# A change to a kernel

A Trainium2 kernel in raw Bass. Each change is traced through the code before it is run; then its result is given, and at the end why.

## The inputs

From the reference program:

~~~python
kernel_name = 'mk_vit_tower_d2_tok_img768_r4_24424e'
~~~

The reference program's inputs, by name, type and shape:

~~~text
x: float32 [64, 3, 64, 64]
L0_tok_ln_gamma: float32 [3840]
L0_tok_ln_beta: float32 [3840]
L0_tok_w: float32 [3840, 192]
L0_tok_b: float32 [192]
L0_attn_w_qkv: float32 [192, 576]
L0_attn_b_qkv: float32 [576]
L0_attn_scale: float32 [12]
L0_attn_w_proj: float32 [192, 192]
L0_attn_b_proj: float32 [192]
L0_ffn_gumbel_weights: float32 [3]
L0_ffn_n1l_g: float32 [192]
L0_ffn_n1l_b: float32 [192]
L0_ffn_n1s_g: float32 [192]
L0_ffn_n1s_b: float32 [192]
L0_ffn_w_qkv: float32 [192, 576]
L0_ffn_w_proj: float32 [192, 192]
L0_ffn_b_proj: float32 [192]
L0_ffn_n2l_g: float32 [192]
L0_ffn_n2l_b: float32 [192]
L0_ffn_n2s_g: float32 [192]
L0_ffn_n2s_b: float32 [192]
L0_ffn_w_fc1: float32 [192, 768]
L0_ffn_b_fc1: float32 [768]
L0_ffn_w_fc2: float32 [768, 192]
L0_ffn_b_fc2: float32 [192]
L1_attn_W_attn: float32 [576, 192]
L1_attn_W_out: float32 [192, 192]
L1_attn_lambda_q1: float32 [8]
L1_attn_lambda_k1: float32 [8]
L1_attn_lambda_q2: float32 [8]
L1_attn_lambda_k2: float32 [8]
L1_ffn_Wg: float32 [192, 4]
L1_ffn_bg: float32 [4]
L1_ffn_We: float32 [4, 192, 8]
L1_ffn_be: float32 [4, 8]
L1_ffn_W1: float32 [4, 8, 192, 768]
L1_ffn_b1: float32 [4, 8, 768]
L1_ffn_W2: float32 [4, 8, 768, 192]
L1_ffn_b2: float32 [4, 8, 192]
~~~

## The kernel

This version passes the check below. Parts that the changes do not touch are left out, as marked.

~~~python
from contextlib import ExitStack
import numpy as np
import concourse.bass as bass
from concourse import mybir
from concourse.alu_op_type import AluOpType as ALU
ACT = mybir.ActivationFunctionType
F32 = mybir.dt.float32
U32 = mybir.dt.uint32
I32 = mybir.dt.int32
F16 = mybir.dt.float16
AX_X = mybir.AxisListType.X
P = 128
B, NCH, IMG, PATCH = 64, 3, 64, 16
SIDE = IMG // PATCH
NTOK = SIDE * SIDE
TOK = B * NTOK
T = TOK // P
TB = P // NTOK
D = 192
HC = D // 2
H, HH, HD = 12, 6, 16
QUAD = 32
QB = QUAD // NTOK
QH = QUAD // HD
HALF = TOK // 2
IB = B // 2
HID = 768
MC = HID // P
NSH = 5
NF = NCH * ((PATCH + 2) ** 2 - 4)
FC, FP = 8, P
SQ = 32
NPATCH = PATCH * PATCH * NSH * NCH
KEEP = (D, D // 2, D // 3)
G, E, KG, KE = 4, 8, 2, 4
NE = G * E
EPS_LN, EPS_GATE = 1e-5, 1e-6
LAMBDA_INIT = 0.8 - 0.6 * float(np.exp(-0.3 * 12))
KSEL = KG * KE
SLOTS = TOK
W2N = MC * D + MC
AHEAD = 4
STAGE = 2
REST = D - P
W1N = HID + MC // 2 * P
ROWN = D + NE
MAXT = KSEL * T + NE
GROUPS = ((0, 4), (4, 8))
NEG = -1.0e30
def tower_order():
    return [
# ... lines 52 to 60 left out
        ("front", "B", (1, 0)), ("av", "B", (0, 5)), ("ln", "M", 0), ("V", "B", 1), ("put", "M", 0), ("xT", "M", 0), ("back", "B", (1, 0)),
        ("lambda", "D", 0), ("front", "B", (1, 1)), ("back", "B", (1, 1)), ("fc1", "M", (0, 0, 3)), ("av", "B", (1, 0)), ("fc1", "M", (0, 1, 3)),
        ("av", "B", (1, 1)), ("fc2", "M", 0), ("fc2", "M", 1), ("ffn", "M", 0), ("ffn", "M", 1), ("fc2", "M", 2), ("ffn", "M", 2), ("fc2", "M", 3),
        ("av", "B", (1, 2)), ("ffn", "M", 3), ("av", "B", (1, 3)), ("ln", "D", 0), ("av", "B", (1, 4)), ("put", "D", 0), ("av", "B", (1, 5)),
        ("ln", "M", 1), ("put", "M", 1), ("xT", "D", 0), ("heads_in", "D", 0), ("xT", "M", 1), ("heads_in", "D", 1), ("fc1", "M", (1, 0, 2)),
        ("scores", "D", 0), ("probs", "D", 0), ("fc1", "M", (1, 0, 1)), ("heads_in", "D", 2), ("fc1", "M", (1, 0, 0)), ("scores", "D", 1),
        ("fc1", "M", (1, 1, 2)), ("heads_out", "D", 0), ("scores", "D", 2), ("heads_in", "D", 3), ("heads_add", "D", 0), ("fc1", "M", (1, 1, 1)),
        ("probs", "D", 1), ("probs", "D", 2), ("fc1", "M", (1, 1, 0)), ("scores", "D", 3), ("fc2", "M", 4), ("fc2", "M", 5), ("fc2", "M", 6),
        ("fc2", "M", 7), ("ffn", "M", 4), ("ffn", "M", 5), ("heads_out", "D", 1), ("heads_out", "D", 2), ("ffn", "M", 6), ("ffn", "M", 7),
        ("ln", "D", 1), ("probs", "D", 3), ("put", "D", 1), ("heads_add", "D", 1), ("heads_add", "D", 2), ("xT", "D", 1), ("heads_in", "D", 4),
        ("scores", "D", 4), ("heads_out", "D", 3), ("probs", "D", 4), ("heads_add", "D", 3), ("ln", "R", 0), ("heads_in", "D", 5), ("scores", "D", 5),
        ("heads_in", "D", 6), ("heads_in", "D", 7), ("heads_out", "D", 4), ("norm", "R", 0), ("scores", "D", 6), ("probs", "D", 5),
        ("scores", "D", 7), ("heads_out", "D", 5), ("probs", "D", 6), ("heads_add", "D", 4), ("heads_out", "D", 6), ("probs", "D", 7),
        ("heads_add", "D", 5), ("gates", "R", 0), ("heads_out", "D", 7), ("heads_add", "D", 6), ("heads_add", "D", 7), ("ln", "R", 1),
        ("begin", "R", 0), ("norm", "R", 1), ("gates", "R", 1), ("slots", "R", 0), ("slots", "R", 1), ("counts", "R", 0), ("begin", "R", 1),
        ("table", "R", 0),
    ]
def pixel_layout():
    order = [(c, i, j) for c in range(NCH) for i in range(-1, PATCH + 1) for j in range(-1, PATCH + 1)
             if not (i in (-1, PATCH) and j in (-1, PATCH))]
    moves = [(0, 0), (0, -1), (0, 1), (-1, 0), (1, 0)]
    rows = np.full((NSH, FC * FP), -1, np.int64)
    for f, (c, i, j) in enumerate(order):
        for v, (di, dj) in enumerate(moves):
            pi, pj = i - di, j - dj
            if 0 <= pi < PATCH and 0 <= pj < PATCH:
                rows[v, f] = (pi * PATCH + pj) * NSH * NCH + v * NCH + c
    return order, rows
def attended(n, s):
    return tuple(4 * n + s - d if 0 <= s - d < 4 else None for d in range(3))
def repeat(ap, axis, n):
    ap = ap.unsqueeze(axis)
    shape = list(ap.shape)
    shape[axis] = n
    return ap.broadcast_to(shape)
def vit_tower(nc, a, out):
    ctx = ExitStack()
    with ctx:
        def sb(name, shape, dtype=F32):
            return ctx.enter_context(nc.sbuf_tensor(name, shape, dtype))
        normed_rows = nc.dram_tensor("normed_rows", (TOK + P, ROWN), F32, kind="Internal").ap()
        sems = {}
        def sem(name):
            if name not in sems:
                sems[name] = ctx.enter_context(nc.semaphore(name))
            return sems[name]
# ... lines 107 to 130 left out
        weights["D"] = sb("wqkvD", [HC, 2, 3 * D])
        wout = {L: sb(f"wout{L}", [HC, 2, D]) for L in "ABS"}
        wout["D"] = sb("woutD", [P, 2, D])
# ... lines 134 to 165 left out
        V = v_space[:, 0:T * D].rearrange("p (t d) -> p t d", t=T)
        xT = sb("xT", [HC, 2, TOK])
# ... lines 168 to 182 left out
        def view(parts, n):
            v = arena[0:parts, at[0]:at[0] + n]
            at[0] += n
            return v
# ... lines 187 to 251 left out
        def gview(which, part):
            return gparts[which, part]
        bank = [ctx.enter_context(nc.psum_tensor(f"bank{i}", [P, 512], F32)) for i in range(8)]
        full = [sem(f"bank{i}_full") for i in range(8)]
        free = [sem(f"bank{i}_free") for i in range(8)]
        uses, used = {}, [0] * 8
        turn, by_turn = {}, []
        def use(b, *key):
            uses[key] = (b, used[b])
            used[b] += 1
        def claim(*key):
            b, k = uses[key]
            if k:
                nc.tensor.wait_ge(free[b], k)
            return bank[b]
        def filled(eng, *key):
            b, k = uses[key]
            eng.wait_ge(full[b], k + 1)
            return bank[b]
        def was_read(eng, *key):
            b, k = uses[key]
            eng.wait_ge(free[b], k + 1)
        def full_of(*key):
            return full[uses[key][0]]
        def free_of(*key):
            return free[uses[key][0]]
        ORDER = tower_order()
        def plan(step, L, n):
            if step == "tok" and n == 0:
                for t in range(T):
                    use(t, "tok", t)
            elif step == "xT":
                for k in range(2):
                    use(k, L, "xT", n, k)
            elif step == "qk":
                half, f = n
                for o in (f, 2 + f):
                    use(2 + o // 2, L, "qk", half, o)
            elif step == "V":
                for t in range(4 * n, 4 * n + 4):
# ... lines 292 to 306 left out
                use(7, "bias")
            elif step == "fc1":
                half, part, i = n
                for m in range(3 * part, 3 * part + 3):
                    use(m % 3, "fc1", i, m)
            elif step == "fc2":
                use(n % 3, "fc2", n)
            elif step == "heads_in":
                use(4 + n % 2, L, "qk", n)
                use(6, L, "V", n)
            elif step == "heads_out":
                use(7, L, "oT", n)
                use(3, L, "proj", n)
            elif step == "norm":
                for q in range(*GROUPS[n]):
                    use(q % 2, "R", "xT", q)
                use(2, "logit", n)
            elif step == "slots":
                use(2, "place", n)
# ... lines 326 to 338 left out
        def load(eng, lot, dst, src):
            lots[lot] = lots.get(lot, 0) + 16
            eng.dma_start(dst, src).then_inc(sem(f"in_{lot}"), 16)
        LOT = {"fold": 16, "const": 16 * 4, "late": 16 * 6, "A": 16 * 2, "B": 16 * 2, "D": 16 * 2, "mlp": 16 * 2, "small": 16 * 10, "tokb": 16,
               "route": 16 * 2}
        def loaded(eng, lot):
            eng.wait_ge(sem(f"in_{lot}"), LOT[lot])
        halves = "(k p) n -> p k n"
        def load_expert(eng, u, e):
            one = bass.ds(e, 1)
            eng.dma_start(mo_w1[u], a["moe_w1"][one].rearrange("o p n -> p (o n)")).then_inc(sem(f"in_expert{u}"), 16)
            eng.dma_start(mo_w2[u], a["moe_w2"][one].rearrange("o p n -> p (o n)")).then_inc(sem(f"in_expert{u}"), 16)
        def expert_start(eng, e, least):
            return eng.value_load(starts[0:1, bass.ds(e, 1)], min_val=least, max_val=MAXT)
# ... lines 353 to 399 left out
        COL = {"bqkA": 0, "n1l": 4, "n1s": 8, "n2l": 12, "n2s": 16, "scaleA": 20, "bvA": 22}
        @block.gpsimd
        def _(pool):
            step = [0]
            def link(ins):
                step[0] += 1
                ins.then_inc(sem("pool_step"), 1)
                pool.wait_ge(sem("pool_step"), step[0])
            nc.gpsimd.memset(ones[:], 1.0).then_inc(sem("ones_set"), 1)
            nc.gpsimd.memset(minus_half[:], -0.5).then_inc(sem("ones_set"), 1)
            pool.wait_ge(sem("ones_set"), 2)
            tt = nc.gpsimd.tensor_tensor
            def fold_sums():
                loaded(pool, "fold")
                nc.gpsimd.tensor_copy(cnt_wide[:], repeat(cnt, 2, SQ)).then_inc(sem("cnt_widened"), 1)
                for c in range(FC):
                    pool.wait_ge(sem("weff"), c + 1)
                    ins = tt(out=foldsum, in0=foldsum, in1=weff[:, c, 0:D], op=ALU.add) if c else nc.gpsimd.tensor_copy(foldsum, weff[:, c, 0:D])
                    if c < FC - 1:
                        link(ins)
                ins.then_inc(sem("fold_summed"), 1)
            def tok_rstd(n):
                s = slice(4 * n, 4 * n + 4)
                pool.wait_ge(sem("tokvar"), n + 1)
                nc.gpsimd.tensor_tensor(out=tokst[:, s, 3:4].rearrange("p t o -> p (t o)"), in0=tokst[:, s, 2:3].rearrange("p t o -> p (t o)"), in1=minus_half[:, s],
                                        op=ALU.pow).then_inc(sem("tokrstd"), 1)
# ... lines 426 to 431 left out
                def times(dst, src, g, p0, p1):
                    link(nc.gpsimd.tensor_scalar(out=dst, in0=src, scalar1=gum[p0:p1, g:g + 1], scalar2=None, op0=ALU.mult))
# ... lines 434 to 438 left out
                    for c0, c1, g in ((0, KEEP[2], 4), (KEEP[2], KEEP[1], 3), (KEEP[1], D, 0)):
                        times(bias[L + "S"][:, c0:c1], bias[L][:, c0:c1], g, 0, P)
                for i in range(3):
                    nc.gpsimd.tensor_scalar(out=w2s[i][:], in0=w2[:, :, 0:KEEP[i]], scalar1=gum[:, i:i + 1], scalar2=None, op0=ALU.mult).then_inc(sem("small_weights"), 1)
            ln = [0]
            def ln_rstd(L, n):
                s = slice(*GROUPS[n])
                ln[0] += 1
                pool.wait_ge(sem("ln_stats"), ln[0])
                link(nc.gpsimd.tensor_scalar(out=rstd[:, s], in0=mv[:, s, 1:2].rearrange("p t o -> p (t o)"), scalar1=EPS_LN, scalar2=None, op0=ALU.add))
                nc.gpsimd.tensor_tensor(out=rstd[:, s], in0=rstd[:, s], in1=minus_half[:, s], op=ALU.pow).then_inc(sem("ln_rstd"), 1)
            def clear_values():
                for t in range(T):
                    filled(pool, "tok", t)
                for n in range(2):
                    nc.gpsimd.memset(spread_v[n], 0.0).then_inc(sem("values_clear"), 1)
            def add_bias(L, n):
                if n == 0:
                    loaded(pool, "small")
                if L == "A":
                    pool.wait_ge(sem("bias_made"), 1)
                by = bias[L + "S"] if L in "BM" and n else bias[L]
                res = h if L == "A" else z
                for t in range(4 * n, 4 * n + 4):
                    pool.wait_ge(sem(f"normed_{L}"), t + 1)
                    nc.gpsimd.tensor_tensor(out=res[:, t, :], in0=res[:, t, :], in1=by[:], op=ALU.add).then_inc(sem(f"biased_{L}"), 1)
            def weigh(t):
                pool.wait_ge(sem("D_probs"), t + 1)
                was_read(pool, "D", "V", t)
                if t >= 2:
                    pool.wait_ge(full_of("D", "oT", t - 2), uses["D", "oT", t - 2][1] + 1)
                p = peff[t % 2].rearrange("p (a b) -> p b a", a=H)
                v = V[:, t, :].rearrange("p (b x) -> p b x", x=HD)
                nc.gpsimd.tensor_tensor(out=prodV[t % 2].rearrange("p (b a x) -> p b a x", a=H, x=HD), in0=repeat(p, 3, HD), in1=repeat(v, 2, H), op=ALU.mult).then_inc(sem("D_weighed"), 1)
            def zero_rows():
                was_read(pool, "fc2", T - 1)
                nc.gpsimd.memset(padrow, 0.0).then_inc(sem("pad_ready"), 1)
# ... lines 476 to 510 left out
            pool.wait_ge(sem("table_built"), 1)
            pool.wait_ge(sem("rows_stored"), 16 * (len(GROUPS) + 1))
            for n in range(4):
                if n:
# ... lines 515 to 547 left out
        def _(act):
            for c in range(FC):
                act.wait_ge(sem(f"in_pixels{c}"), 16)
                nc.scalar.activation(xsq[:, c], xf[:, c], ACT.Square).then_inc(sem("squares"), 1)
            act.wait_ge(sem("square_sums"), 1)
            nc.scalar.activation(square_rows[:], bank[T - 1][:, 256:512], ACT.Copy).then_inc(sem("square_rows"), 1)
            AFFINE = {"A": None, "B": (COL["n1l"], COL["n1s"]), "M": (COL["n2l"], COL["n2s"]), "D": None}
            def transposed(L, n):
                for k in range(2):
                    ps = filled(act, L, "xT", n, k)
                    dst = xT[:, k, n * HALF:(n + 1) * HALF]
                    if AFFINE[L]:
                        c = AFFINE[L][n] + k
                        ins = nc.scalar.activation(dst, ps[0:HC, :], ACT.Identity, scale=cols_sb[:, c:c + 1], bias=cols_sb[:, c + 2:c + 3])
                    else:
                        ins = nc.scalar.activation(dst, ps[0:HC, :], ACT.Copy)
                    ins.then_inc(free_of(L, "xT", n, k), 1)
            def transposed_rows(t0, t1):
                for t in range(t0, t1):
                    ps = filled(act, "R", "xT", t)
                    nc.scalar.activation(xT[:, :, t * P:(t + 1) * P], ps[0:HC, 0:2 * P].rearrange("p (k x) -> p k x", k=2), ACT.Copy).then_inc(free_of("R", "xT", t), 1)
            def gate_exps(g):
                act.wait_ge(sem("gate_shifted"), 2 * g + 1)
                nc.scalar.activation(gview("E", "d"), gview("E", "d"), ACT.Exp).then_inc(sem("gate_exp"), 1)
                act.wait_ge(sem("gate_shifted"), 2 * g + 2)
                nc.scalar.activation(gview("G", "d"), gview("G", "d"), ACT.Exp).then_inc(sem("gate_exp"), 1)
            def number_rows(t0, t1):
                for t in range(t0, t1):
                    act.wait_ge(sem("row_hot"), t + 1)
                    hot = row_hot[:, t, :, :].rearrange("p x k -> p (x k)")
                    nc.scalar.activation(hot, hot, ACT.Copy, scale=less_tok[:, t:t + 1]).then_inc(sem("row_numbers"), 1)
            def sums_begin(t0, t1):
                ps = filled(act, "cT", t0)
                nc.scalar.activation(cT[:, t0:t1, :].rearrange("p t x -> p (t x)"), ps[0:NE, 0:(t1 - t0) * P], ACT.Copy).then_inc(free_of("cT", t0), 1)
                for t in range(t0, t1, 2):
                    ps = filled(act, "y0", t)
                    nc.scalar.activation(y[:, t:t + 2, :].rearrange("p t d -> p (t d)"), ps[:, 0:2 * D], ACT.Copy).then_inc(free_of("y0", t), 1)
            def store_qk(L, n, f):
                for o in (f, 2 + f):
                    ps = filled(act, L, "qk", n, o)
                    if L == "A":
                        ins = nc.scalar.activation(qk[n][:, o, :], ps[0:HC, :], ACT.Identity, bias=cols_sb[:, COL["bqkA"] + o:COL["bqkA"] + o + 1])
                    else:
                        ins = nc.scalar.activation(qk[n][:, o, :], ps[0:HC, :], ACT.Copy)
                    ins.then_inc(free_of(L, "qk", n, o), 1)
            def store_v(L, n):
                for t in range(4 * n, 4 * n + 4):
                    ps = filled(act, L, "V", t)
                    v = ps[:, 0:D].rearrange("p (h q x) -> p h q x", q=2, x=HD)
                    if L == "A" and t == 4 * n:
                        act.wait_ge(sem("values_clear"), n + 1)
                    nc.scalar.activation(spread_v[n][:, t - 4 * n, :, 0, 0:HD], v[:, :, 0, :], ACT.Copy)
                    nc.scalar.activation(spread_v[n][:, t - 4 * n, :, 1, HD:2 * HD], v[:, :, 1, :], ACT.Copy).then_inc(free_of(L, "V", t), 1)
            def exps(L, n, f):
                if L == "A":
                    act.wait_ge(sem("A_shifted"), 2 * n + f + 1)
                else:
                    was_read(act, L, "score", n, f)
                p = prob[n][:, f, :]
                nc.scalar.activation(p, p, ACT.Exp, scale={"A": 1.0, "B": HD ** -0.5}[L]).then_inc(sem(f"{L}_exp"), 1)
            def attend(L, n, s):
                _, q, _ = attended(n, s)
                if q is not None:
                    ps = filled(act, L, "oT", q)
                    k = turn[L, q]
                    if k >= 2:
                        act.wait_ge(full_of(*by_turn[k - 2][:1], "proj", by_turn[k - 2][1]), uses[by_turn[k - 2][0], "proj", by_turn[k - 2][1]][1] + 1)
                    nc.scalar.activation(oT[:, k % 2, :, :].rearrange("p k x -> p (k x)"), ps[0:HC, 0:2 * P], ACT.Copy).then_inc(free_of(L, "oT", q), 1)
            def widen_bias():
                c = COL["bvA"]
                for k in range(2):
                    nc.scalar.activation(value_bias[:, k, :], ones[0:HC, :], ACT.Copy, scale=cols_sb[:, c + k:c + k + 1]).then_inc(sem("bias_wide"), 1)
            def hidden(n, part, i):
                for m in range(3 * part, 3 * part + 3):
                    ps = filled(act, "fc1", i, m)
                    nc.scalar.activation(hT[i][:, m, :], ps[:, :], ACT.Gelu, bias=b1_sb[:, m:m + 1]).then_inc(free_of("fc1", i, m), 1)
            def store_qv(t):
                ps = filled(act, "D", "qk", t)
                nc.scalar.activation(qD[:, t, :], ps[:, 0:D], ACT.Copy).then_inc(sem("D_queries"), 1)
                ps = filled(act, "D", "V", t)
                nc.scalar.activation(V[:, t, :], ps[:, 0:D], ACT.Copy).then_inc(free_of("D", "V", t), 1)
            def head_exps(t):
                act.wait_ge(sem("D_shifted"), t + 1)
                nc.scalar.activation(scD[t % 3], scD[t % 3], ACT.Exp, scale=(HD // 2) ** -0.5).then_inc(sem("D_exp"), 1)
            def store_heads(q):
                ps = filled(act, "D", "oT", q)
                if q >= 2:
                    act.wait_ge(full_of("D", "proj", q - 2), uses["D", "proj", q - 2][1] + 1)
                nc.scalar.activation(oT_heads[:, q % 2, :, :].rearrange("p k x -> p (k x)"), ps[:, 0:2 * P], ACT.Copy).then_inc(free_of("D", "oT", q), 1)
            loaded(act, "small")
            act.wait_ge(sem("ones_set"), 2)
# ... lines 639 to 672 left out
            def expert(e, first, end):
                u = e % AHEAD
                if e and e + AHEAD - 1 < NE:
                    act.wait_ge(full[0], first + moe_base[0])
                    load_expert(act, (u + AHEAD - 1) % AHEAD, e + AHEAD - 1)
                b1 = mo_w2[u][:, MC * D:W2N]
                act.wait_ge(sem(f"in_expert{u}"), 32 * (e // AHEAD + 1))
                with act.Fori(first, end) as i:
                    act.wait_ge(full[0], i + moe_base[0])
                    for m in range(MC):
                        act.wait_ge(full[2 + m], i + (moe_base[2 + m] + 1))
                        nc.scalar.activation(mo_hT[:, m, :], bank[2 + m][:, 0:P], ACT.Gelu, bias=b1[:, m:m + 1]).then_inc(free[2 + m], 1)
            act.wait_ge(sem("table_ready"), 1)
            first, end = expert_start(act, 0, 0), expert_start(act, 1, 1)
# ... lines 687 to 691 left out
        def _(dve):
            step = [0]
            def link(ins):
                step[0] += 1
                ins.then_inc(sem("dve_step"), 1)
                dve.wait_ge(sem("dve_step"), step[0])
            tt, ts, stt = nc.vector.tensor_tensor, nc.vector.tensor_scalar, nc.vector.scalar_tensor_tensor
            loaded(dve, "fold")
            nc.vector.tensor_copy(weff[:, :, D:D + 1], cnt.unsqueeze(2)).then_inc(sem("means_column"), 1)
            for c in range(FC):
                dve.wait_ge(sem(f"in_filters{c}"), 16)
                ins = ts(out=weff[:, c, 0:D], in0=w5[:, c, 0, :], scalar1=gamma5[:, 0, c:c + 1], scalar2=None, op0=ALU.mult)
                for v in range(NSH):
                    if v:
                        ins = stt(out=weff[:, c, 0:D], in0=w5[:, c, v, :], scalar=gamma5[:, v, c:c + 1], in1=weff[:, c, 0:D], op0=ALU.mult, op1=ALU.add)
                    step[0] += v < NSH - 1
                    ins.then_inc(sem("weff" if v == NSH - 1 else "dve_step"), 1)
                    if c or v:
                        dve.wait_ge(sem("beta_step"), c * NSH + v)
# ... lines 711 to 714 left out
                    if v < NSH - 1:
                        dve.wait_ge(sem("dve_step"), step[0])
            loaded(dve, "const")
            def tokenize(n):
# ... lines 719 to 733 left out
                for t in range(4 * n, 4 * n + 5):
                    if t < 4 * n + 4:
                        ps = bank[uses["tok", t][0]]
                        stt(out=tmpt[:, t % 2, :], in0=colsum[:], scalar=tokst[:, t, 0:1], in1=ps[:, 0:D], op0=ALU.mult, op1=ALU.subtract).then_inc(free_of("tok", t), 1)
                    if t > 4 * n:
                        q = t - 1
                        was_read(dve, "tok", q)
                        link(stt(out=h[:, q, :], in0=tmpt[:, q % 2, :], scalar=tokst[:, q, 3:4], in1=cbias[:], op0=ALU.mult, op1=ALU.add))
            ln = {}
            def ln_stats(L, n):
                src = h if L == "R" else STREAMS[L][0]
                t0, t1 = GROUPS[n]
                if L == "z":
                    was_read(dve, "A", "proj", 4 * n + 3)
                elif L == "B":
                    dve.wait_ge(sem("normed_z"), 4 * n + 4)
                elif L == "M":
                    was_read(dve, "B", "proj", 4 * n + 3)
                elif L == "R":
                    for t in range(t0, t1):
                        was_read(dve, "D", "proj", t)
                for t in range(t0, t1):
                    ins = nc.vector.bn_stats(out=stats[:, t, :], in_=src[:, t, :])
                link(ins)
                for t in range(t0, t1):
                    ins = nc.vector.bn_aggr(out=mv[:, t, :], in_=stats[:, t, :])
                ins.then_inc(sem("ln_stats"), 1)
                ln[L, n] = len(ln) + 1
            STREAMS = {"A": (h, xn), "z": (h, z), "B": (z, xn), "M": (z, xn), "D": (h, xn)}
            def layernorm(L, n):
                src, dst = STREAMS[L]
                dve.wait_ge(sem("ln_rstd"), ln[L, n])
                for t in range(4 * n, 4 * n + 4):
                    ts(out=dst[:, t, :], in0=src[:, t, :], scalar1=mv[:, t, 0:1], scalar2=rstd[:, t:t + 1],
                       op0=ALU.subtract, op1=ALU.mult).then_inc(sem(f"normed_{L}"), 1)
            def spread(L, n, f):
                was_read(dve, L, "qk", n, f)
                for hh in range(QH):
                    ins = ts(out=qbd[2 * n + f][:, :, hh, :], in0=qk[n][:, f, :].rearrange("p (b i) -> p b i", i=NTOK),
                             scalar1=headmask[:, hh:hh + 1], scalar2=None, op0=ALU.mult)
                ins.then_inc(sem(f"{L}_spread"), 1)
            def softmax_front(L, n, f):
                ps = filled(dve, L, "score", n, f)
                sc = ps[0:HC, :].rearrange("p (b j) -> p b j", j=NTOK)
                p = prob[n][:, f, :].rearrange("p (b j) -> p b j", j=NTOK)
                if L == "A":
                    stt(out=p, in0=sc, scalar=cols_sb[:, COL["scaleA"] + f:COL["scaleA"] + f + 1], in1=repeat(selfmask[:], 1, IB), op0=ALU.mult, op1=ALU.add).then_inc(free_of(L, "score", n, f), 1)
                    was_read(dve, L, "score", n, f)
                    sc = p
                link(nc.vector.reduce_max(smx[:, f, :], sc, AX_X))
                tt(out=p, in0=sc, in1=repeat(smx[:, f, :], 2, NTOK), op=ALU.subtract).then_inc(sem("A_shifted") if L == "A" else free_of(L, "score", n, f), 1)
            def softmax_back(L, n, f):
                p = prob[n][:, f, :].rearrange("p (b j) -> p b j", j=NTOK)
                dve.wait_ge(sem(f"{L}_exp"), 2 * n + f + 1)
                link(nc.vector.reduce_sum(ssum[:, f, :], p, AX_X))
                link(nc.vector.reciprocal(srec[:, f, :], ssum[:, f, :]))
                tt(out=p, in0=p, in1=repeat(srec[:, f, :], 2, NTOK), op=ALU.mult).then_inc(sem(f"{L}_probs"), 1)
            def attend(L, n, s):
                res = {"A": h, "B": z}[L]
                t, _, p = attended(n, s)
                if t is not None:
                    ps = filled(dve, L, "PT", t)
                    k = turn[L, t]
                    if k >= 3:
                        dve.wait_ge(full_of(*by_turn[k - 3][:1], "oT", by_turn[k - 3][1]), uses[by_turn[k - 3][0], "oT", by_turn[k - 3][1]][1] + 1)
                    src = ps[:, 0:D].rearrange("p (h i) -> p h i", i=NTOK)
                    tt(out=ptbd[k % 3], in0=repeat(src, 2, TB),
                       in1=repeat(repeat(blockmask[:], 1, H), 3, NTOK), op=ALU.mult).then_inc(free_of(L, "PT", t), 1)
                if p is not None:
                    dve.wait_ge(sem(f"biased_{L}"), p + 1)
                    ps = filled(dve, L, "proj", p)
                    tt(out=res[:, p, :], in0=ps[:, 0:D], in1=res[:, p, :], op=ALU.add).then_inc(free_of(L, "proj", p), 1)
            def add_ffn(t):
                dve.wait_ge(sem("biased_M"), t + 1)
                ps = filled(dve, "fc2", t)
                tt(out=z[:, t, :], in0=ps[:, 0:D], in1=z[:, t, :], op=ALU.add).then_inc(free_of("fc2", t), 1)
                was_read(dve, "fc2", t)
                link(tt(out=h[:, t, :], in0=z[:, t, :], in1=h[:, t, :], op=ALU.add))
# ... lines 812 to 826 left out
            def choose_top(which, lg, R, n, k):
                a4 = cmpa[:, 0:R * n * n].rearrange("p (r a b) -> p r a b", a=n, b=n)
                other, own = repeat(lg, 2, n), repeat(lg, 3, n)
                chosen, d, mx = gview(which, "sel"), gview(which, "d"), gview(which, "mx")
                link(nc.vector.reduce_max(mx, lg, AX_X))
                tt(out=d, in0=lg, in1=repeat(mx, 2, n), op=ALU.subtract).then_inc(sem("gate_shifted"), 1)
                link(tt(out=a4, in0=other, in1=own, op=ALU.subtract))
                least = tri[:].rearrange("p (a b) -> p a b", b=E)[:, 0:n, 0:n]
                link(tt(out=a4, in0=a4, in1=repeat(least, 1, R), op=ALU.is_ge))
                link(nc.vector.reduce_sum(chosen, a4, AX_X))
                link(ts(out=chosen, in0=chosen, scalar1=float(k), scalar2=None, op0=ALU.is_lt))
            def top_gates(which, R, n, order):
                chosen, d, mx = gview(which, "sel"), gview(which, "d"), gview(which, "mx")
                dve.wait_ge(sem("gate_exp"), order)
                link(tt(out=d, in0=d, in1=chosen, op=ALU.mult))
                link(nc.vector.reduce_sum(mx, d, AX_X))
                link(nc.vector.reciprocal(mx, mx))
                link(tt(out=d, in0=d, in1=repeat(mx, 2, n), op=ALU.mult))
                link(stt(out=d, in0=d, scalar=EPS_GATE, in1=d, op0=ALU.is_ge, op1=ALU.mult))
            def normalize_rows(n):
                dve.wait_ge(sem("ln_rstd"), ln["R", n])
                for t in range(*GROUPS[n]):
                    ts(out=xrow[:, t, 0:D], in0=h[:, t, :], scalar1=mv[:, t, 0:1], scalar2=rstd[:, t:t + 1],
                       op0=ALU.subtract, op1=ALU.mult).then_inc(sem("normed_R"), 1)
            def gates(g, t0, t1):
                R = t1 - t0
# ... lines 853 to 874 left out
            def slots(g, t0, t1):
                R = t1 - t0
# ... lines 877 to 890 left out
            def rows_hot(t0, t1):
                for t in range(t0, t1):
                    tt(out=row_hot[:, t, :, :], in0=iota_wide[:], in1=repeat(picks_rows[:, t, :], 1, P), op=ALU.is_equal).then_inc(sem("row_hot"), 1)
            def choose(t0, t1):
                for t in range(t0, t1):
                    ins = nc.vector.max(out=top8[:, t, :], in_=key[:, t, :])
                link(ins)
                link(ts(out=slots_u[:, t0:t1, :], in0=top8[:, t0:t1, :], scalar1=1.0, scalar2=None, op0=ALU.subtract))
# ... lines 899 to 947 left out
            def head_probs(q):
                sc, mx = scD[q % 3], mxD[q % 3]
                sc3 = sc.rearrange("p (s x) -> p s x", x=H)
                dve.wait_ge(sem("D_exp"), q + 1)
                link(nc.vector.reduce_sum(mx, sc3, AX_X))
                link(nc.vector.reciprocal(mx, mx))
                link(tt(out=mx, in0=mx, in1=headfac[:].rearrange("p s h -> p (s h)"), op=ALU.mult))
                link(tt(out=sc3, in0=sc3, in1=repeat(mx, 2, H), op=ALU.mult))
                if q >= 2:
                    dve.wait_ge(sem("D_weighed"), q - 1)
                tt(out=peff[q % 2], in0=sc[:, 0:H * H], in1=sc[:, H * H:2 * H * H], op=ALU.add).then_inc(sem("D_probs"), 1)
            def add_heads(q):
                ps = filled(dve, "D", "proj", q)
                tt(out=h[:, q, :], in0=ps[:, 0:D], in1=h[:, q, :], op=ALU.add).then_inc(free_of("D", "proj", q), 1)
# ... lines 962 to 1012 left out
            def stage_rows(i):
                dve.wait_ge(sem("rows_in"), i * 16 + 16)
                dve.wait_ge(full[1], i + moe_base[1])
                nc.vector.tensor_copy(mo_gates[:, bass.ds(i % 4 * NE, NE)], mo_stage[:, bass.ds(i % STAGE * ROWN + D, NE)])
                nc.vector.tensor_copy(mo_x[:, D:2 * P], mo_stage[:, bass.ds(i % STAGE * ROWN + P, REST)])
                nc.vector.tensor_copy(mo_x[:, 0:D], mo_stage[:, bass.ds(i % STAGE * ROWN, D)]).then_inc(sem("rows_staged"), 1)
            def take_columns(i):
                dve.wait_ge(full[1], i + (moe_base[1] + 1))
                nc.vector.tensor_copy(mo_xT.rearrange("p k t -> p (k t)"), bank[1][:, 0:2 * P]).then_inc(free[1], 1)
            dve.wait_ge(sem("table_ready"), 1)
            stage_rows(0)
            take_columns(0)
            stage_rows(1)
            with dve.Fori(0, NE) as e:
                first = dve.value_load(starts[0:1, bass.ds(e, 1)], min_val=0, max_val=MAXT - 1)
                end = dve.value_load(starts[0:1, bass.ds(e + 1, 1)], min_val=1, max_val=MAXT)
                with dve.Fori(first, end) as i:
# ... lines 1030 to 1036 left out
                    dve.wait_ge(full[0], summing)
                    ts(out=mo_new[:, bass.ds(new, D)], in0=bank[0][:, 0:D], scalar1=mo_gates[:, bass.ds(gate, 1)], scalar2=None, op0=ALU.mult).then_inc(free[0], 1)
                    dve.sem_inc(sem("scaling"), 1)
                    dve.wait_ge(sem("result_free"), added)
# ... lines 1041 to 1045 left out
        def _(pe):
            mm = nc.tensor.matmul
            pe.wait_ge(sem("ones_set"), 2)
            def tokenize():
                pe.wait_ge(sem("means_column"), 1)
                def tokens(c, t0, t1):
                    for t in range(t0, t1):
                        ps = claim("tok", t) if c == 0 else bank[t]
                        mm(ps[:, 0:D + 1], xf[:, c, t * P:(t + 1) * P], weff[:, c, :], start=(c == 0), stop=(c == FC - 1))
                def squares(c):
                    pe.wait_ge(sem("squares"), c + 1)
                    for q in range(4):
                        ins = mm(bank[T - 1][q * SQ:(q + 1) * SQ, 256:512], cnt_wide[:, c, :], xsq[:, c, q * (TOK // 4):(q + 1) * (TOK // 4)],
                                 start=False, stop=(c == FC - 1), skip_group_check=True)
                    return ins
                def square_columns(t0, t1):
                    for t in range(t0, t1):
                        q, at = t // 2 * SQ, t % 2 * P
                        mm(bank[t][:, D + 1:D + 2], square_rows[q:q + 1, at:at + P], ones[q:q + 1, 0:1], start=False, stop=True, skip_group_check=True).then_inc(full_of("tok", t), 1)
                pe.wait_ge(sem("cnt_widened"), 1)
                for c in range(FC - 1):
# ... lines 1067 to 1080 left out
                pe.wait_ge(sem("square_rows"), 1)
                square_columns(0, T // 2)
                tokens(c, T // 2, T)
                square_columns(T // 2, T)
                loaded(pe, "const")
            def transposes(L, n):
                for k in range(2):
                    ps = claim(L, "xT", n, k)
                    for j in range(4):
                        t = 4 * n + j
                        if k == 0:
                            pe.wait_ge(sem(f"normed_{L}"), t + 1)
                        ins = nc.tensor.transpose(ps[0:HC, j * P:(j + 1) * P], xn[:, t, k * HC:(k + 1) * HC], ident[:])
                    ins.then_inc(full_of(L, "xT", n, k), 1)
            def queries_keys(L, n, f):
                W = weights[L]
                loaded(pe, L)
                for k in range(2):
                    was_read(pe, L, "xT", n, k)
                for o in (f, 2 + f):
                    ps = claim(L, "qk", n, o)
                    for k in range(2):
                        ins = mm(ps[0:HC, :], W[:, k, o * HC:(o + 1) * HC], xT[:, k, n * HALF:(n + 1) * HALF], start=(k == 0), stop=(k == 1))
                    ins.then_inc(full_of(L, "qk", n, o), 1)
            def values(L, n):
                W = weights[L]
                loaded(pe, L)
                for k in range(2):
                    was_read(pe, L, "xT", n, k)
                for t in range(4 * n, 4 * n + 4):
                    ps = claim(L, "V", t)
                    for k in range(2):
                        ins = mm(ps[:, 0:D], xT[:, k, t * P:(t + 1) * P], W[:, k, 2 * D:3 * D], start=(k == 0), stop=(k == 1))
                    ins.then_inc(full_of(L, "V", t), 1)
            def scores(L, n, f):
                pe.wait_ge(sem(f"{L}_spread"), 2 * n + f + 1)
                was_read(pe, L, "qk", n, 2 + f)
                ps = claim(L, "score", n, f)
                for b in range(IB):
                    for r in range(0, HC, QUAD):
                        ins = mm(ps[r:r + QUAD, b * NTOK:(b + 1) * NTOK], qbd[2 * n + f][r:r + QUAD, b, :, :].rearrange("p h i -> p (h i)"),
                                 qk[n][r:r + QUAD, 2 + f, b * NTOK:(b + 1) * NTOK], start=True, stop=True)
                ins.then_inc(full_of(L, "score", n, f), 1)
# ... lines 1124 to 1149 left out
            def make_bias():
                loaded(pe, "A")
                pe.wait_ge(sem("bias_wide"), 2)
                ps = claim("bias")
                for k in range(2):
                    ins = mm(ps[:, 0:D], value_bias[:, k, :], wout["A"][:, k, :], start=(k == 0), stop=(k == 1))
                ins.then_inc(full_of("bias"), 1)
            def hidden(n, part, i):
                for k in range(2):
                    was_read(pe, "M", "xT", n, k)
                if n == 0:
                    loaded(pe, "mlp")
                p0, p1, ks = ((0, HC, (1,)), (KEEP[2], KEEP[1], (0,)), (0, KEEP[2], (0,)), (0, HC, (0, 1)))[i]
                for m in range(3 * part, 3 * part + 3):
                    ps = claim("fc1", i, m)
                    for k in ks:
                        ins = mm(ps[:, :], w1[p0:p1, k, m * P:(m + 1) * P], xT[p0:p1, k, n * HALF:(n + 1) * HALF], start=(i >= 2 and k == 0), stop=(k == ks[-1]), skip_group_check=(i < 2))
                    ins.then_inc(full_of("fc1", i, m), 1)
            def ffn_out(t):
                ps = claim("fc2", t)
# ... lines 1170 to 1174 left out
                else:
# ... lines 1176 to 1178 left out
                    for i in range(3):
                        for m in range(MC):
                            ins = mm(ps[:, 0:KEEP[i]], hT[i][:, m, col], w2s[i][:, m, :], start=(i == 0 and m == 0), stop=(i == 2 and m == MC - 1))
                ins.then_inc(full_of("fc2", t), 1)
            def heads_in(t):
                loaded(pe, "D")
                W = weights["D"]
                for k in range(2):
                    was_read(pe, "D", "xT", t // 4, k)
                for name, c0, c1 in (("qk", 0, 2 * D), ("V", 2 * D, 3 * D)):
                    ps = claim("D", name, t)
                    for k in range(2):
                        ins = mm(ps[:, 0:c1 - c0], xT[:, k, t * P:(t + 1) * P], W[:, k, c0:c1], start=(k == 0), stop=(k == 1))
                    ins.then_inc(full_of("D", name, t), 1)
            def heads_out(q):
                pe.wait_ge(sem("D_weighed"), q + 1)
                ps = claim("D", "oT", q)
                for b in range(H):
                    mm(ps[:, 0:P], prodV[q % 2][:, b * D:b * D + P], ident[:], start=(b == 0), stop=(b == H - 1))
                for b in range(H):
                    r = b % 2 * REST
                    ins = mm(ps[r:r + REST, P:2 * P], prodV[q % 2][:, b * D + P:(b + 1) * D], ident[:], start=(b < 2), stop=(b >= H - 2))
                ins.then_inc(full_of("D", "oT", q), 1)
                was_read(pe, "D", "oT", q)
                ps = claim("D", "proj", q)
                for k in range(2):
                    ins = mm(ps[:, 0:D], oT_heads[:, q % 2, k, :], wout["D"][:, k, :], start=(k == 0), stop=(k == 1))
                ins.then_inc(full_of("D", "proj", q), 1)
            def logits(g, t0, t1):
                for t in range(t0, t1):
                    pe.wait_ge(sem("normed_R"), t + 1)
                    ps = claim("R", "xT", t)
                    for k in range(2):
                        ins = nc.tensor.transpose(ps[0:HC, k * P:(k + 1) * P], xrow[:, t, k * HC:(k + 1) * HC], ident[:])
                    ins.then_inc(full_of("R", "xT", t), 1)
                ps = claim("logit", g)
                for t in range(t0, t1):
                    was_read(pe, "R", "xT", t)
                    for k in range(2):
                        ins = mm(ps[:, (t - t0) * (G + NE):(t - t0 + 1) * (G + NE)], xT[:, k, t * P:(t + 1) * P], wr[:, k, :], start=(k == 0), stop=(k == 1))
                ins.then_inc(full_of("logit", g), 1)
            def places(g, t0, t1):
                if g == 0:
                    loaded(pe, "late")
                pe.wait_ge(sem("chosen"), g + 1)
                ps = claim("place", g)
                mm(ps[:, 0:(t1 - t0) * NE], ones[:], earlier[:, t0:t1, :], start=True, stop=False)
                mm(ps[:, 0:(t1 - t0) * NE], prefix[:], sel[:, t0:t1, :], start=False, stop=True).then_inc(full_of("place", g), 1)
            def sums_begin(t0, t1):
                pe.wait_ge(sem("chosen"), GROUPS.index((t0, t1)) + 1)
                ps = claim("cT", t0)
                for t in range(t0, t1):
                    ins = nc.tensor.transpose(ps[0:NE, (t - t0) * P:(t - t0 + 1) * P], xrow[:, t, D:ROWN], ident[:])
                ins.then_inc(full_of("cT", t0), 1)
                was_read(pe, "cT", t0)
                for t in range(t0, t1, 2):
                    ps = claim("y0", t)
                    for q in range(2):
                        ins = mm(ps[:, q * D:(q + 1) * D], cT[:, t + q, :], b2all[:], start=True, stop=True)
                    ins.then_inc(full_of("y0", t), 1)
            for step_name, L, n in ORDER:
# ... lines 1240 to 1255 left out
                elif step_name == "fc2":
                    ffn_out(n)
                elif step_name == "heads_in":
                    heads_in(n)
                elif step_name == "heads_out":
                    heads_out(n)
                elif step_name == "norm":
                    logits(n, *GROUPS[n])
                elif step_name == "slots":
                    places(n, *GROUPS[n])
                elif step_name == "counts":
                    mm(claim("counts")[:, 0:NE], ones[:], earlier[:, T, :], start=True, stop=True).then_inc(full_of("counts"), 1)
                elif step_name == "table":
                    pe.wait_ge(sem("table_ready"), 1)
# ... lines 1270 to 1282 left out
            def transpose_rows(i):
                pe.wait_ge(sem("rows_staged"), i + 1)
                for k in range(2):
                    ins = nc.tensor.transpose(bank[1][:, k * P:(k + 1) * P], mo_x[:, k * P:(k + 1) * P], ident[:])
                ins.then_inc(full[1], 1)
# ... lines 1288 to 1290 left out
            def expert(e, first, end):
# ... lines 1292 to 1295 left out
                with pe.Fori(first, end) as i:
# ... lines 1297 to 1299 left out
                    for m in range(MC):
                        r, c = m % 2 * REST, HID + m // 2 * P
                        mm(bank[2 + m][:, 0:P], w1e[r:r + REST, c:c + P], mo_xT[r:r + REST, 1, :], start=False, stop=True).then_inc(full[2 + m], 1)
                    transpose_rows(i + 1)
                    pe.wait_ge(free[0], i + moe_base[0])
# ... lines 1305 to 1316 left out
def kernel(**inputs):
# ... lines 1318 to 1327 left out
    def by_shift(a):
        a = np.concatenate([a, np.zeros((1,) + a.shape[1:], a.dtype)])
        return a[rows]
    w5 = by_shift(i["L0_tok_w"]).reshape(NSH, FC, FP, D).transpose(1, 2, 0, 3)
    arr = {
# ... lines 1333 to 1340 left out
        "woutD": np.stack([i["L1_attn_W_out"].T[:P], np.tile(i["L1_attn_W_out"].T[P:], (2, 1))], 1),
# ... lines 1342 to 1356 left out
    arr["iota"] = np.tile(np.arange(P, dtype=f32)[None], (P, 1))
    arr["slot1"] = np.tile((np.arange(NE) * SLOTS + 1.0).astype(f32)[None], (P, 1))
    arr["prefix"] = (np.arange(P)[:, None] < np.arange(P)[None, :]).astype(f32)
    arr["steps"] = np.tile((np.arange(1, T) * P).astype(f32)[None], (P, 1))
    arr["tri"] = np.tile(np.where(np.arange(E)[None, :] < np.arange(E)[:, None], 0.0, np.finfo(f32).tiny).astype(f32).reshape(1, E * E), (P, 1))
# ... lines 1362 to 1375 left out
    aps = {k: nc.dram_tensor(f"in_{k}_dram", arrays[f"in_{k}_dram"].shape, F32, kind="ExternalInput").ap() for k in arr}
    out = nc.dram_tensor("out_0_dram", (TOK + P, D), F32, kind="ExternalOutput").ap()
# ... lines 1378 to 1381 left out
~~~

## The check

Each version is built for the chip and then run in the instruction-level simulator with its race detector on. The run must end, and the outputs must be finite and agree with the reference within bounds. A version can fail by a data race, a semaphore race, a deadlock, NaN or inf, wrong values, a read of memory that it has not written, or a refusal by the build. The simulator fills memory that was never written with NaN and refuses most reads of bytes that still belong to an earlier tile. The race detector takes semaphore waits and drains, with what follows from them, as order. Queue order serves between TensorE's matmuls and transposes, except in the row-tile case below; on another engine it does not order a compute instruction's write after an earlier compute instruction's read, whatever the distance. It also counts as data races, when nothing orders them, two engines on one PSUM bank and 32-partition quadrant, reads included; two matmuls from different row tiles of one tiling mode into one bank and quadrant; and two Pool instructions in which different Q7 cores both read or both write the same 16 partitions, the cores being counted from each operand's start partition. A wait on an engine's compute instruction covers its earlier compute instructions. Most reads of SBUF or PSUM bytes last written under another tensor's name are refused, padding included.

## Change 1, to the kernel above

~~~diff
--- before.py
+++ after.py
@@ -64,14 +64,17 @@
         ("av", "B", (1, 2)), ("ffn", "M", 3), ("av", "B", (1, 3)), ("ln", "D", 0), ("av", "B", (1, 4)), ("put", "D", 0), ("av", "B", (1, 5)),
         ("ln", "M", 1), ("put", "M", 1), ("xT", "D", 0), ("heads_in", "D", 0), ("xT", "M", 1), ("heads_in", "D", 1), ("fc1", "M", (1, 0, 2)),
         ("scores", "D", 0), ("probs", "D", 0), ("fc1", "M", (1, 0, 1)), ("heads_in", "D", 2), ("fc1", "M", (1, 0, 0)), ("scores", "D", 1),
-        ("fc1", "M", (1, 1, 2)), ("heads_out", "D", 0), ("scores", "D", 2), ("heads_in", "D", 3), ("heads_add", "D", 0), ("fc1", "M", (1, 1, 1)),
-        ("probs", "D", 1), ("probs", "D", 2), ("fc1", "M", (1, 1, 0)), ("scores", "D", 3), ("fc2", "M", 4), ("fc2", "M", 5), ("fc2", "M", 6),
-        ("fc2", "M", 7), ("ffn", "M", 4), ("ffn", "M", 5), ("heads_out", "D", 1), ("heads_out", "D", 2), ("ffn", "M", 6), ("ffn", "M", 7),
-        ("ln", "D", 1), ("probs", "D", 3), ("put", "D", 1), ("heads_add", "D", 1), ("heads_add", "D", 2), ("xT", "D", 1), ("heads_in", "D", 4),
-        ("scores", "D", 4), ("heads_out", "D", 3), ("probs", "D", 4), ("heads_add", "D", 3), ("ln", "R", 0), ("heads_in", "D", 5), ("scores", "D", 5),
-        ("heads_in", "D", 6), ("heads_in", "D", 7), ("heads_out", "D", 4), ("norm", "R", 0), ("scores", "D", 6), ("probs", "D", 5),
-        ("scores", "D", 7), ("heads_out", "D", 5), ("probs", "D", 6), ("heads_add", "D", 4), ("heads_out", "D", 6), ("probs", "D", 7),
-        ("heads_add", "D", 5), ("gates", "R", 0), ("heads_out", "D", 7), ("heads_add", "D", 6), ("heads_add", "D", 7), ("ln", "R", 1),
+        ("fc1", "M", (1, 1, 2)), ("heads_out", "D", 0), ("heads_proj", "D", 0), ("scores", "D", 2), ("heads_in", "D", 3), ("heads_add", "D", 0), ("fc1", "M", (1, 1, 1)),
+        ("probs", "D", 1), ("probs", "D", 2), ("fc1", "M", (1, 1, 0)), ("scores", "D", 3),
+        ("fc2", "M", 4), ("ffn", "M", 4), ("ln", "D", 1), ("heads_out", "D", 1), ("probs", "D", 3), ("put", "D", 1), ("xT", "D", 1), ("heads_proj", "D", 1),
+        ("heads_in", "D", 4), ("heads_add", "D", 1), ("fc2", "M", 5), ("scores", "D", 4), ("ffn", "M", 5), ("ln", "D", 2), ("heads_out", "D", 2),
+        ("probs", "D", 4), ("put", "D", 2), ("xT", "D", 2), ("heads_proj", "D", 2), ("heads_in", "D", 5), ("heads_add", "D", 2), ("fc2", "M", 6),
+        ("scores", "D", 5), ("ffn", "M", 6), ("ln", "D", 3), ("heads_out", "D", 3), ("probs", "D", 5), ("put", "D", 3), ("xT", "D", 3),
+        ("heads_proj", "D", 3), ("heads_in", "D", 6), ("heads_add", "D", 3), ("ln", "R", 0), ("fc2", "M", 7), ("scores", "D", 6), ("ffn", "M", 7),
+        ("ln", "D", 4), ("norm", "R", 0), ("heads_out", "D", 4), ("probs", "D", 6), ("put", "D", 4), ("xT", "D", 4), ("heads_proj", "D", 4),
+        ("heads_in", "D", 7), ("heads_add", "D", 4), ("scores", "D", 7), ("heads_out", "D", 5), ("heads_proj", "D", 5), ("heads_out", "D", 6),
+        ("heads_proj", "D", 6), ("heads_add", "D", 5), ("probs", "D", 7), ("heads_add", "D", 6), ("gates", "R", 0), ("heads_out", "D", 7), ("heads_proj", "D", 7),
+        ("heads_add", "D", 7), ("ln", "R", 1),
         ("begin", "R", 0), ("norm", "R", 1), ("gates", "R", 1), ("slots", "R", 0), ("slots", "R", 1), ("counts", "R", 0), ("begin", "R", 1),
         ("table", "R", 0),
     ]
@@ -88,6 +91,8 @@
     return order, rows
 def attended(n, s):
     return tuple(4 * n + s - d if 0 <= s - d < 4 else None for d in range(3))
+def group(L, n):
+    return (n + 3, n + 4) if L == "D" and n else GROUPS[n]
 def repeat(ap, axis, n):
     ap = ap.unsqueeze(axis)
     shape = list(ap.shape)
@@ -282,7 +287,7 @@
                     use(t, "tok", t)
             elif step == "xT":
                 for k in range(2):
-                    use(k, L, "xT", n, k)
+                    use(2 if L == "D" and n else k, L, "xT", n, k)
             elif step == "qk":
                 half, f = n
                 for o in (f, 2 + f):
@@ -310,12 +315,13 @@
                 for m in range(3 * part, 3 * part + 3):
                     use(m % 3, "fc1", i, m)
             elif step == "fc2":
-                use(n % 3, "fc2", n)
+                use(n % 3 if n < 4 else n % 2, "fc2", n)
             elif step == "heads_in":
                 use(4 + n % 2, L, "qk", n)
                 use(6, L, "V", n)
             elif step == "heads_out":
                 use(7, L, "oT", n)
+            elif step == "heads_proj":
                 use(3, L, "proj", n)
             elif step == "norm":
                 for q in range(*GROUPS[n]):
@@ -442,7 +448,7 @@
                     nc.gpsimd.tensor_scalar(out=w2s[i][:], in0=w2[:, :, 0:KEEP[i]], scalar1=gum[:, i:i + 1], scalar2=None, op0=ALU.mult).then_inc(sem("small_weights"), 1)
             ln = [0]
             def ln_rstd(L, n):
-                s = slice(*GROUPS[n])
+                s = slice(*group(L, n))
                 ln[0] += 1
                 pool.wait_ge(sem("ln_stats"), ln[0])
                 link(nc.gpsimd.tensor_scalar(out=rstd[:, s], in0=mv[:, s, 1:2].rearrange("p t o -> p (t o)"), scalar1=EPS_LN, scalar2=None, op0=ALU.add))
@@ -553,8 +559,14 @@
             nc.scalar.activation(square_rows[:], bank[T - 1][:, 256:512], ACT.Copy).then_inc(sem("square_rows"), 1)
             AFFINE = {"A": None, "B": (COL["n1l"], COL["n1s"]), "M": (COL["n2l"], COL["n2s"]), "D": None}
             def transposed(L, n):
+                t0, t1 = group(L, n)
                 for k in range(2):
                     ps = filled(act, L, "xT", n, k)
+                    if t1 - t0 == 1:
+                        if k:
+                            both = ps[0:HC, 0:2 * P].rearrange("p (k x) -> p k x", k=2)
+                            nc.scalar.activation(xT[:, :, t0 * P:t1 * P], both, ACT.Copy).then_inc(free_of(L, "xT", n, k), 2)
+                        continue
                     dst = xT[:, k, n * HALF:(n + 1) * HALF]
                     if AFFINE[L]:
                         c = AFFINE[L][n] + k
@@ -742,7 +754,7 @@
             ln = {}
             def ln_stats(L, n):
                 src = h if L == "R" else STREAMS[L][0]
-                t0, t1 = GROUPS[n]
+                t0, t1 = group(L, n)
                 if L == "z":
                     was_read(dve, "A", "proj", 4 * n + 3)
                 elif L == "B":
@@ -763,7 +775,7 @@
             def layernorm(L, n):
                 src, dst = STREAMS[L]
                 dve.wait_ge(sem("ln_rstd"), ln[L, n])
-                for t in range(4 * n, 4 * n + 4):
+                for t in range(*group(L, n)):
                     ts(out=dst[:, t, :], in0=src[:, t, :], scalar1=mv[:, t, 0:1], scalar2=rstd[:, t:t + 1],
                        op0=ALU.subtract, op1=ALU.mult).then_inc(sem(f"normed_{L}"), 1)
             def spread(L, n, f):
@@ -1084,10 +1096,11 @@
                 square_columns(T // 2, T)
                 loaded(pe, "const")
             def transposes(L, n):
+                t0, t1 = group(L, n)
                 for k in range(2):
-                    ps = claim(L, "xT", n, k)
-                    for j in range(4):
-                        t = 4 * n + j
+                    ps = bank[uses[L, "xT", n, k][0]] if k and t1 - t0 == 1 else claim(L, "xT", n, k)
+                    for t in range(t0, t1):
+                        j = k if t1 - t0 == 1 else t - t0
                         if k == 0:
                             pe.wait_ge(sem(f"normed_{L}"), t + 1)
                         ins = nc.tensor.transpose(ps[0:HC, j * P:(j + 1) * P], xn[:, t, k * HC:(k + 1) * HC], ident[:])
@@ -1184,7 +1197,7 @@
                 loaded(pe, "D")
                 W = weights["D"]
                 for k in range(2):
-                    was_read(pe, "D", "xT", t // 4, k)
+                    was_read(pe, "D", "xT", max(t - 3, 0), k)
                 for name, c0, c1 in (("qk", 0, 2 * D), ("V", 2 * D, 3 * D)):
                     ps = claim("D", name, t)
                     for k in range(2):
@@ -1199,6 +1212,7 @@
                     r = b % 2 * REST
                     ins = mm(ps[r:r + REST, P:2 * P], prodV[q % 2][:, b * D + P:(b + 1) * D], ident[:], start=(b < 2), stop=(b >= H - 2))
                 ins.then_inc(full_of("D", "oT", q), 1)
+            def heads_proj(q):
                 was_read(pe, "D", "oT", q)
                 ps = claim("D", "proj", q)
                 for k in range(2):
@@ -1259,6 +1273,8 @@
                     heads_in(n)
                 elif step_name == "heads_out":
                     heads_out(n)
+                elif step_name == "heads_proj":
+                    heads_proj(n)
                 elif step_name == "norm":
                     logits(n, *GROUPS[n])
                 elif step_name == "slots":
~~~

### Trace

1. Hunks in diff order.
 - `tower_order`: the tail is reordered. D layer norms 1 to 4 now cover one token tile each, "heads_proj" is a separate step, and fc2/ffn 4..7 are interleaved with them.
 - New `group(L, n)`: (n+3, n+4) for D with n≥1, else `GROUPS[n]`.
 - `plan`: D "xT" with n≥1 uses bank 2 for both k. fc2 4..7 uses banks 0 and 1. "proj" on bank 3 moves to "heads_proj".
 - Pool `ln_rstd`, DVE `ln_stats` and `layernorm`: slices of `mv`, `rstd`, `xn` come from `group`.
 - ACT `transposed`: for one tile, a single copy of 2·128 columns and a free increment of 2.
 - PE `transposes`: no claim for k=1 of one tile, and column block j=k.
 - PE `heads_in`: waits for D xT number max(t-3, 0).
 - PE `heads_out` is split, and dispatch gains "heads_proj".

2. `group`, by hand: D 0 → (0,4), D 1 → (4,5), D 2 → (5,6), D 4 → (7,8). M 1 → (4,8), and R goes through `GROUPS`. `heads_in` for t=0..3 gives index 0, t=4 gives 1, t=7 gives 4. Every tile is covered once. `normed_D` counts 4, 5, 6, 7, 8, and PE waits t+1 = 5 for D 1, which tile 4's `ts` supplies.

3. Bank 2 pair. Say D 1 k=0 gets use number u and k=1 gets u+1. PE claims k=0 with `free[2] >= u`, transposes into columns 0..127 and increments full to u+1. It then transposes k=1 into columns 128..255 of the same bank, making full u+2. Does ACT read too soon? It waits `full >= u+1`, continues, then waits u+2 before its one read, so PE and ACT never share the bank. The free increment of 2 takes free from u to u+2, and `was_read` for k=1 wants u+2. The counts agree. The output `xT[:, :, t0*P:t1*P]` and input `ps[0:HC, 0:2*P]` are both [96, 2, 128], which is the form `transposed_rows` already has.

4. Old readers of the bytes now written. `xn[:, 4]` was read by the M 1 transposes. Before put D 1, DVE runs `add_ffn(4)`, which waits for fc2 4 full, a PE instruction after those transposes, so they are covered. `xT` columns 512..639 were read by fc1 of half 1; ACT waits for the D 1 transposes, which PE issues after the last fc1. `rstd[:, 4:5]` is rewritten by Pool after waiting on `ln_stats`, whose increment sits on a DVE instruction later than the M 1 `layernorm`. All three are ordered.

5. Source of the statistics. `ln_stats("D", 1)` reads `h[:, 4]`, written by `add_ffn(4)` under `link`, and ffn 4 stands directly before ln D 1. The same holds for 5/2, 6/3 and 7/4. `heads_add` 4 changes `h[:, 4]` after put D 4, long after put D 1; its wait on proj 4 follows through PE from `normed_D`. ln R 0 waits for proj 0..3 to be read, and heads_add 3 is just before it.

6. fc2 on banks 0 and 1. fc2 4 takes bank 0, fc2 5 bank 1, fc2 6 bank 0, fc2 7 bank 1. Each ffn comes before the next fc2 of the same bank in the order, so the frees arrive. norm R 0 then takes banks 0 and 1 for q=0..3, with ffn 6 and 7 already earlier on DVE. No cycle there.

7. Head pipeline after the split. `store_heads(q)` waits for proj q-2. For q=6 that is proj 4, which PE issues before heads_out 5. The sequence heads_out 5, heads_proj 5, heads_out 6 keeps bank 7 released by ACT before its reuse. `weigh(6)` waits for oT 4, and heads_out 4 precedes probs 6. This drains.

8. Uses of bank 2 at the end, in order, up to xT D 4: xT D 1, xT D 2, xT D 3 (two each), then norm R 0 with `use(2, "logit", n)`, then xT D 4 (two); norm R 1's logit comes later. Who frees logit 0 before xT D 4? PE's `claim("D", "xT", 4, 0)` waits for `free[2]` to include logit 0's release.
 In the printed ACT functions nothing reads "logit": `gate_exps` works on `gview("E", "d")` and `gview("G", "d")` after `gate_shifted`. In DVE's `normalize_rows` nothing reads it either. The gate arithmetic (`choose_top` with `lg`) belongs to `gates`, whose body is left out, as is the DVE dispatch; the release therefore sits in the step ("gates", "R", 0) as far as the printed lines show.

9. Place of that step. The new order runs: norm R 0, heads_out 4, probs 6, put D 4, xT D 4, heads_proj 4, heads_in 7, heads_add 4, scores 7, ..., heads_add 5, probs 7, heads_add 6, gates R 0. On DVE, `add_heads(4)` precedes gates R 0 and starts with `filled(dve, "D", "proj", 4)`. On PE, heads_proj 4 follows xT D 4 in one program.
 So PE stands at `nc.tensor.wait_ge(free[2], k)` for xT D 4, needing logit 0 freed. DVE passes put D 4 and stands at heads_add 4, needing bank 3 full for proj 4, which PE has not issued. Neither moves.

10. Is there a way out? In the old order bank 2 had no claim between norm R 0 and gates R 0: xT D 1 was on banks 0 and 1 and came before norm R 0, and norm R 1 came after gates R 0. The new bank-2 assignment is what creates the claim. Pool cannot free it: by the Trainium skill's PSUM page GPSIMD has no PSUM access. ACT could only do it in an unseen line, and the printed ACT functions for "norm" and "gates" do not. xT D 1, 2 and 3 come before norm R 0 and find only ACT frees, so the run gets as far as D 4.

11. Weighing. The counts, slices and old readers of the new one-tile path close. The wait of xT D 4 on logit 0, against heads_add 4 ahead of gates R 0, closes into a cycle on every schedule, before any output is finished. The remaining doubt is the unprinted body of `gates` and the DVE dispatch. The forecast is a hang between PE and DVE.

Verdict before the run: it deadlocks (chance of passing: 7 in 100).

### Result

The version deadlocked.

~~~text
DeadlockException: Deadlock detected!
simulate(): machine quiescent with 6 timeline(s) still parked — deadlock:
  Core 0: PE waits for DVE, DVE waits for PE.
  The program has branches, so an instruction said to be still to come may never run.
  Core 0: PE is stuck at I-5795 (EventSemaphore, just before kernel.py:1106): bank2_free (Sem110) is 28 and must be >= 29. DVE I-3310 (TensorTensor, kernel.py:871) would add 1, but comes 17 instructions after I-3280, where DVE is stuck; 39 more instructions would add to it.
  Core 0: DVE is stuck at I-3280 (TensorTensor, kernel.py:973): bank3_full (Sem103) is 17 and must be >= 18. PE I-5801 (Matmult, kernel.py:1219) would add 1, but comes 5 instructions after I-5795, where PE is stuck; 36 more instructions would add to it.
  Core 0: SP is stuck at I-104 (DMACopy, kernel.py:355): bank3_free (Sem111) is 17 and must be >= 21. DVE I-3280 (TensorTensor, kernel.py:973) would add 1, but DVE is stuck at it; 36 more instructions would add to it.
  Core 0: ACT is stuck at I-823 (EventSemaphore, just before kernel.py:568): bank2_full (Sem102) is 29 and must be >= 30. PE I-5796 (Matmult, kernel.py:1106) would add 1, but comes 1 instruction after I-5795, where PE is stuck; 39 more instructions would add to it.
  Core 0: PL is stuck at I-348 (EventSemaphore, just before kernel.py:478): D_probs (Sem170) is 7 and must be >= 8. DVE I-3302 (TensorTensor, kernel.py:970) would add 1, but comes 12 instructions after I-3280, where DVE is stuck.
~~~

## Trying a fix

Step 9 found it: PE lacks bank2_free 29, logit 0's release at DVE I-3310, while DVE at I-3280 lacks bank3_full 18, proj 4. One side must stop waiting; bank 0 for xT D 4 does that without moving any step, its previous users being freed by ACT.

~~~diff
--- before.py
+++ after.py
@@ -288,5 +288,5 @@
             elif step == "xT":
                 for k in range(2):
-                    use(2 if L == "D" and n else k, L, "xT", n, k)
+                    use((2 if n < 4 else 0) if L == "D" and n else k, L, "xT", n, k)
             elif step == "qk":
                 half, f = n
~~~

Bank 0 was last used by the row transposes of norm R 0, which ACT frees without DVE's gates. Both halves of xT D 4 stay in one bank, so the double free still counts right, and logit 0 keeps bank 2 until gates R 0. The remaining heads steps drain when followed by hand. The risk is arena sharing in left-out lines, such as rows of norm R 0 written before the last D tile, which the deadlock may have hidden. Chance of passing: 77 in 100.

The patched version passed the check.

The run confirms that xT D 4 on bank 0 ends the deadlock and that the arena doubt was unfounded for this check; the patched version was not run on a chip. The patch cures the fault and gives up no step of the change. "its previous users being freed by ACT" is too wide: fc2 6 on bank 0 is freed by DVE's `add_ffn`. Moving gates R 0 ahead of heads_add 4 is another place to mend, untested.

## Why change 1 failed

The deciding rule comes from the code's waits: each engine takes its stream in order, so a claim must not need a release that stands, on the reading engine, behind a wait for the claiming engine's own later work. Before the change no printed step claimed bank 2 between norm R 0 and gates R 0. A chip would hang as well: the same semaphore waits can never be met (not run).

The trace in hindsight. Steps 8 to 10 decided it. Step 7's "This drains" is false of the whole run: proj 4, on which its chain rests, is never issued, as step 9 then shows. Step 8's list of bank 2 stops short: `use(2, "place", n)` for slots R 0 and R 1 follows norm R 1's logit, which does not touch the cycle.

Step 8 placed the release in gates R 0 although that body was left out. The message settles that a DVE instruction after heads_add 4 would give it, and with that step 11's doubt about the unprinted DVE dispatch. The patched version, which changes only the bank of xT D 4, bears out step 10's view that the bank-2 assignment creates the claim. It also drains the rest of the head pipeline.

To carry over. When a reordered schedule gives a step a new PSUM bank, list that bank's uses in order and check that each earlier use's release does not sit, on its reading engine, behind a wait for work that the claiming engine issues later.
